# A change to a kernel

A Trainium2 kernel in raw Bass. Each change is traced through the code before it is run; then its result is given, and at the end why.

## The inputs

From the reference program:

~~~python
kernel_name = 'mk_macaron_d1_jaxref_r8_ff24c4'
~~~

The reference program's inputs, by name, type and shape:

~~~text
L0_attn_hidden_states: float32 [1, 2048, 256]
L0_attn_in_proj_w: float32 [256, 1344]
L0_attn_conv_w: float32 [768, 4]
L0_attn_conv_b: float32 [768]
L0_attn_A_log: float32 [64]
L0_attn_D: float32 [64]
L0_attn_dt_bias: float32 [64]
L0_attn_norm_w: float32 [512]
L0_attn_out_proj_w: float32 [512, 256]
L0_ffn_lut: float32 [16]
L0_ffn_gate_idx: int32 [688, 256]
L0_ffn_up_idx: int32 [688, 256]
L0_ffn_down_idx: int32 [256, 688]
~~~

## The kernel

This version passes the check below. Parts that the changes do not touch are left out, as marked.

~~~python
from contextlib import ExitStack
import concourse.bass as bass
from concourse import mybir
F32 = mybir.dt.float32
F32R = mybir.dt.float32r
I32 = mybir.dt.int32
ALU = mybir.AluOpType
ACT = mybir.ActivationFunctionType
P = 128
L = 2048
HID = 256
KC = HID // P
TILES = L // P
GT = 4
GROUPS = TILES // GT
GN = GT * P
FF = 688
FCH = 6
FLAST = FF - 5 * P
LUT = 16
INTER = 512
HEADS = 64
PD = INTER // HEADS
NS = 128
KCONV = 4
CONV = INTER + 2 * NS
PROJ = 2 * INTER + 2 * NS + HEADS
PCH = 11
# ... lines 29 to 31 left out
BLOCKS = L // Q
HG = 16
EPS = 1e-5
MUP_Z, MUP_X = 0.25, 0.5
GUC = 11
def split_mm(pe, out, w_hi, w_lo, x_hi, x_lo, start, stop):
# ... lines 38 to 44 stand in the diff
        gu_idx = sb("gu_idx", [P, GUC, HID], I32)
        dn_idx = sb("dn_idx", [P, 2, FF], I32)
        mask = [sb(f"mask{b}", [P, LUT, HID], F32R) for b in range(2)]
        lut = sb("lut_bc", [P, LUT])
        lut_h, lut_l = sb("lut_h", [P, LUT], F32R), sb("lut_l", [P, LUT], F32R)
        diag = sb("diag", [P, LUT, 2, P], F32R)
        win_raw = sb("win_raw", [P, KC, PROJ])
        wout_raw = sb("wout_raw", [P, 4, HID])
        bank = [ctx.enter_context(nc.psum_tensor(f"look{b}", [P, 2, 2, P], F32)) for b in range(2)]
        idx_pad, gate_in, up_in, mix_in, down_in, lut_in, x_in, small_in, win_in, wout_in = map(sem, (
            "idx_pad", "gate_in", "up_in", "mix_in", "down_in", "lut_in", "x_in", "small_in", "win_in", "wout_in"))
        lut_ok, diag_ok, mask_ok, prod_ok, evac_ok, zeroed, split_hi, wout_s, split_lo, ident_ok = map(sem, (
            "lut_ok", "diag_ok", "mask_ok", "prod_ok", "evac_ok", "zeroed", "split_hi", "wout_s", "split_lo",
            "ident_ok"))
# ... lines 59 to 76 stand in the diff
                sp.dma_start(T["conv_b"][:, :], A["conv_b"].rearrange("(k p) -> p k", p=P)).then_inc(small_in, 16)
                sp.dma_start(T["conv_w"][:, :, :], A["conv_w"].rearrange("(k p) j -> p k j", p=P)
                             ).then_inc(small_in, 16)
                for half in range(2):
                    r = slice(HEADS * half, HEADS * half + HEADS)
                    sp.dma_start(T["a_log"][r, :], A["A_log"].unsqueeze(1)).then_inc(small_in, 16)
                    sp.dma_start(T["dt_b"][r, :], A["dt_bias"].unsqueeze(1)).then_inc(small_in, 16)
                for hh in range(HG):
                    sp.dma_start(T["d_ch"][PD * hh:PD * hh + PD, :],
                                 A["D"].rearrange("(g h) -> h g", h=HG)[hh:hh + 1, :].broadcast_to([PD, 4])
                                 ).then_inc(small_in, 16)
            sp.wait_ge(x_in, 16)
            sp.wait_ge(small_in, 16 * (7 + HG))
        @block.gpsimd
        def _(pool):
            pool.memset(T["ident"][:, :], 0.0).then_inc(ident_ok, 1)
            pool.wait_ge(ident_ok, 1)
            pool.affine_select(out=T["ident"][:, :], in_=T["ident"][:, :], compare_op=ALU.not_equal, fill=1.0,
# ... lines 95 to 103 stand in the diff
                               ALU.subtract)
            pool.tensor_tensor(win[:, 1, :, PCH - 1, HEADS:P], win_raw[:, :, PROJ - HEADS:PROJ],
                               win[:, 0, :, PCH - 1, HEADS:P].bitcast(F32), ALU.subtract)
            pool.wait_ge(split_hi, 3)
            pool.tensor_tensor(wout[:, 1, :, :], wout_raw[:, :, :], wout[:, 0, :, :].bitcast(F32), ALU.subtract)
        @block.vector
        def _(dve):
# ... lines 111 to 116 left out
            for k in range(LUT):
                for hl, part in enumerate((lut_h, lut_l)):
                    dve.tensor_scalar(diag[:, k, hl, :], T["ident"][:, :], part[:, k:k + 1].bitcast(F32), None,
                                      ALU.mult).then_inc(diag_ok, 1)
            def masks(b, src, n, unit):
                dve.wait_ge(prod_ok, unit + 1)
                for k in range(LUT):
# ... lines 124 to 132 stand in the diff
            masks(0, gu_idx[:, GUC - 1, :], HID, GUC - 1)
# ... lines 134 to 148 stand in the diff
                for n, (dst, rows) in enumerate(squares):
# ... lines 150 to 156 stand in the diff
            evac(0, GUC - 1, [(wgu[:, :, kc, GUC - 1, :], P) for kc in range(KC)])
            act.wait_ge(zeroed, 2)
            for n, (m, _, _, fs) in enumerate(DOWN):
                evac((GUC + n) % 2, GUC + n, [(wd[0:rows, :, f, P * m:P * m + P], rows) for f, rows in fs])
            act.wait_ge(wout_in, 16)
            act.wait_ge(small_in, 16 * (7 + HG))
            for k in range(4):
                act.activation(wout_raw[:, k, :], wout_raw[:, k, :], ACT.Copy,
                               scale=T["norm_w"][:, k:k + 1]).then_inc(wout_s, 1)
            act.wait_ge(wout_s, 4)
            act.activation(wout[:, 0, :, :], wout_raw[:, :, :], ACT.Copy).then_inc(split_hi, 1)
        @block.tensor
        def _(pe):
            pe.wait_ge(diag_ok, 2 * LUT)
            def lookup(b, unit):
                pe.wait_ge(evac_ok, unit + 1)
                for n in range(2):
                    for k in range(LUT):
                        if n == 0 and k % 4 == 0:
                            pe.wait_ge(mask_ok, unit * LUT + k + 4)
# ... lines 177 to 190 stand in the diff
        self.mv = sb("mv", [P, GT, 2])
# ... lines 192 to 255 stand in the diff
        gate = [ps(f"gate{b}", [P, GN]) for b in range(2)]
        up = [ps(f"up{b}", [P, GN]) for b in range(2)]
        down = [ps(f"down{b}", [P, 2, HID]) for b in range(2)]
        gate_ok, up_ok, silu_ok, h_ok, h_hi, h_lo = map(sem, ("gate_ok", "up_ok", "silu_ok", "h_ok", "h_hi", "h_lo"))
        down_ok, res_ok, hz, stored = map(sem, ("down_ok", "res_ok", "hz", "stored"))
        wgu, wd, x_res = T["wgu"], T["wd"], T["x_res"]
        xflat = x_res[:, :, :].rearrange("p t c -> p (t c)")
        PAIRS = GT // 2
        block = ctx.enter_context(nc.Block())
        def rows(c):
# ... lines 266 to 276 stand in the diff
                    dve.wait_ge(silu_ok, g * FCH + c + 1)
                    if c < FCH - 1:
                        dve.wait_ge(up_ok, g * (FCH - 1) + c + 1)
                        other = up[c % 2][:, :]
                    else:
                        other = gate[c % 2][64:64 + r, :]
                    dve.tensor_tensor(h[0:r, :], sg[c % 2][0:r, :], other, ALU.mult).then_inc(h_ok, 1)
                    dve.wait_ge(h_hi, g * FCH + c + 1)
                    dve.tensor_tensor(hT[0:r, 1, c, :], h[0:r, :], hT[0:r, 0, c, :].bitcast(F32),
                                      ALU.subtract).then_inc(h_lo, 1)
                    if ahead and c == 0:
                        norm.dve_stats(dve, g + 1)
                    if ahead and c == 2:
                        norm.dve_xn(dve, g + 1)
                    dve.wait_ge(h_lo, g * FCH + c + 1)
                if ahead:
                    norm.dve_lo(dve, g + 1)
                for j in range(PAIRS):
                    dve.wait_ge(down_ok, g * PAIRS + j + 1)
# ... lines 296 to 312 stand in the diff
                    act.wait_ge(gate_ok, g * FCH + c + 1)
                    act.activation(sg[c % 2][0:r, :], gate[c % 2][0:r, :], ACT.Silu).then_inc(silu_ok, 1)
                    act.wait_ge(h_ok, g * FCH + c + 3)
# ... lines 316 to 327 stand in the diff
                    pe.wait_ge(h_ok, g * FCH + c + 1)
                    parts = [(gate[c % 2], c, gate_ok), (up[c % 2], 5 + c, up_ok)] if c < FCH - 1 \
                        else [(gate[c % 2], GUC - 1, gate_ok)]
                    for bank, wc, done in parts:
                        for kc in range(KC):
# ... lines 333 to 354 stand in the diff
                for name in ("wgu", "wd"):
                    chip = T[name][tuple([slice(None)] * len(T[name].shape))].bitcast(F32)
                    sp.dma_start(T[name + "_dram"], chip).then_inc(stored, 16)
                sp.wait_ge(stored, 32)
            else:
                dst = out[0].rearrange("(t p) c -> p t c", p=P)
                for g in range(GROUPS):
# ... lines 362 to 372 stand in the diff
        bank = [ctx.enter_context(nc.psum_tensor(f"pj{b}", [P, GN], F32)) for b in range(4)]
        mm_ok, ev_ok, carry_v, carry_p, tap_v, tap_p = map(sem, ("mm_ok", "ev_ok", "carry_v", "carry_p", "tap_v", "tap_p"))
        w_ok, prod_ok, seen = map(sem, ("w_ok", "prod_ok", "seen"))
        win, cv, zs = T["win"], T["cv"], T["zs"]
        cw, cb = T["conv_w"], T["conv_b"]
        ORDER = (10, 8, 9, 4, 5, 6, 7, 0, 1, 2, 3)
        V_CH, P_CH = (0, 1, 2, 3), (4, 5)
        EV_FREE = 3
        block = ctx.enter_context(nc.Block())
        def evacuated(g, place):
            return g * PCH + (place + 1 + EV_FREE)
        @block.vector
# ... lines 385 to 398 stand in the diff
                    dst = cv[:, c, bass.ds(g * GN, GN)]
                    for k in range(HALO):
                        if k:
                            dve.wait_ge(tap_v, g * (HALO * len(V_CH)) + n)
                        dve.scalar_tensor_tensor(dst, pre[:, c, k:k + GN], cw[:, c, k:k + 1], dst,
                                                 ALU.mult, ALU.add).then_inc(tap_v, 1)
# ... lines 405 to 412 stand in the diff
        @block.gpsimd
# ... lines 414 to 424 stand in the diff
                    after(ev_ok, evacuated(g, ORDER.index(4 + c)))
                    for k in range(HALO):
                        if n or j:
                            after(tap_p, g * (HALO * len(P_CH)) + n)
                        pool.tensor_scalar(prod[:, :], pre[:, c, k:k + GN], cw[:, c, k:k + 1], None,
                                           ALU.mult).then_inc(prod_ok, 1)
                        n += 1
                        after(prod_ok, g * (HALO * len(P_CH)) + n)
# ... lines 433 to 446 stand in the diff
                    src = bank[place % 4][:, :]
                    if c < 4:
                        act.activation(zs[:, c, bass.ds(g * GN, GN)], src, ACT.Silu, scale=MUP_Z).then_inc(ev_ok, 1)
                    elif c < 4 + XCH:
                        x = c - 4
                        if x in V_CH:
                            act.wait_ge(carry_v, g * len(V_CH) + V_CH.index(x) + 1)
                        else:
                            act.wait_ge(carry_p, g * len(P_CH) + P_CH.index(x) + 1)
                        act.activation(pre[:, x, HALO:HALO + GN], src, ACT.Copy)
                        act.activation(cv[:, x, bass.ds(g * GN, GN)], src, ACT.Identity, scale=cw[:, x, HALO:HALO + 1],
                                       bias=cb[:, x:x + 1]).then_inc(ev_ok, 1)
# ... lines 459 to 470 stand in the diff
                    last_user = place - 4 if place >= 4 else PCH - 4 + (place + 1) % 4 - PCH
                    pe.wait_ge(ev_ok, g * PCH + max(last_user + 1 + EV_FREE, 1))
                    for kc in range(KC):
# ... lines 474 to 480 stand in the diff
            over_groups(pe, body)
def build_decay(nc, T):
    with ExitStack() as ctx:
        sb = lambda n, s, d=F32: ctx.enter_context(nc.sbuf_tensor(n, s, d))
        sem = lambda n: ctx.enter_context(nc.semaphore(n))
        H = L // 2
# ... lines 487 to 489 left out
        A = sb("A_neg", [P, 1])
# ... lines 491 to 493 left out
        pt_dt = ctx.enter_context(nc.psum_tensor("pt_dt", [P, HT, 2, HEADS], F32))
        pt_cp = ctx.enter_context(nc.psum_tensor("pt_cp", [P, HT, 2, HEADS], F32))
        pt_d = ctx.enter_context(nc.psum_tensor("pt_d", [HB, P], F32))
        abs_ok, exp_ok, ln_ok, eA_ok, a_ok, u_ok, nd_ok, s_ok, dt_ok, A_ok = map(sem, (
            "abs_ok", "exp_ok", "ln_ok", "eA_ok", "a_ok", "u_ok", "nd_ok", "s_ok", "dt_ok", "A_ok"))
        a0_ok, az_ok, cp_ok, dend_ok, dendT_ok, zero_ok, dma_ok = map(sem, (
            "a0_ok", "az_ok", "cp_ok", "dend_ok", "dendT_ok", "zero_ok", "dma_ok"))
        tr_d, tr_dt, tr_cp = map(sem, ("tr_d", "tr_dt", "tr_cp"))
        halves = [(k, slice(HEADS * k, HEADS * k + HEADS)) for k in range(2)]
        raw = T["dt_raw"]
        block = ctx.enter_context(nc.Block())
        def store_a(eng, k, r):
            eng.wait_ge(az_ok, 1)
            eng.dma_start(T["a_dram"].rearrange("b h i -> h b i")[:, HB * k:HB * k + HB, :],
                          a[r, :].rearrange("h (b i) -> h b i", i=Q)).then_inc(dma_ok, 16)
        @block.vector
        def _(dve):
# ... lines 511 to 515 left out
            dve.tensor_scalar(A[:, :], eA[:, :], -1.0, None, ALU.mult).then_inc(A_ok, 1)
# ... lines 517 to 541 left out
        def _(act):
# ... lines 543 to 551 left out
            act.activation(a[:, :], dt[:, :], ACT.Exp, scale=A[:, 0:1]).then_inc(a_ok, 1)
            store_a(act, *halves[1])
            act.wait_ge(tr_dt, 1)
            act.activation(T["dt_tok"][:, :, :].rearrange("p (k t) h -> p k t h", k=2),
                           pt_dt[:, :, :, :].rearrange("p t k h -> p k t h"), ACT.Copy)
            act.wait_ge(tr_cp, 1)
            for b in range(NB // 2, NB):
                for q in range(4):
                    act.activation(
                        T["cp_g"][Q * q:Q * q + Q, :, b, :].rearrange("p (k t) h -> p k t h", k=2),
                        pt_cp[Q * b:Q * b + Q, :, :, HG * q:HG * q + HG].rearrange("p t k h -> p k t h"), ACT.Copy)
# ... lines 563 to 566 left out
        def _(pe):
            pe.wait_ge(dt_ok, 2)
            for t in range(HT):
                last = pe.transpose(pt_dt[:, t, :, :].rearrange("p k h -> p (k h)"), dt[:, P * t:P * t + P],
                                    T["ident"][:, :])
            last.then_inc(tr_dt, 1)
            pe.wait_ge(cp_ok, 1)
            for t in range(HT):
                last = pe.transpose(pt_cp[:, t, :, :].rearrange("p k h -> p (k h)"), cp[:, P * t:P * t + P],
                                    T["ident"][:, :])
            last.then_inc(tr_cp, 1)
# ... lines 578 to 580 left out
        def _(sp):
            store_a(sp, *halves[0])
            sp.wait_ge(dendT_ok, 1)
            sp.dma_start(T["dend_dram"].rearrange("(k b) h -> b k h", k=2),
                         dendT[:, :].rearrange("b (k h) -> b k h", k=2)).then_inc(dma_ok, 16)
            sp.wait_ge(dma_ok, 48)
def build_scan(nc, T):
    with ExitStack() as ctx:
        sb = lambda n, s, d=F32: ctx.enter_context(nc.sbuf_tensor(n, s, d))
        ps = lambda n, s: ctx.enter_context(nc.psum_tensor(n, s, F32))
        sem = lambda n: ctx.enter_context(nc.semaphore(n))
        HI = HEADS * Q
        d0 = [sb(f"d0_{b}", [P, HI]) for b in range(2)]
        dend = [sb(f"dend_{b}", [P, NB, HEADS]) for b in range(2)]
        eye_q = sb("eye_q", [P, HG * Q])
        lmat = sb("lmat", [P, HEADS, Q])
        mmat = sb("mmat", [P, HEADS, Q])
        xbd = sb("xbd", [P, HEADS, NB, PD])
        xT = [sb(f"xs_{b}", [P, 4, P]) for b in range(4)]
# ... lines 600 to 612 left out
        ytr, outp = ps("ytr", [P, NB, P]), ps("outp", [P, HID])
        names = ("scan_ok", "smul_ok", "xs_ok", "bc_ok", "tr_ok", "gs_ok", "bm_ok", "xdt_ok", "xbd_ok", "xr_ok",
                 "m_ok", "new_ok", "add_ok", "yint_ok", "intra_ok", "yi_ok", "y_ok", "ytr_ok", "yf_ok", "sq_ok",
                 "u_ok", "uhi_ok", "ulo_ok", "red_ok", "ss_ok", "ve_ok", "rs_ok", "out_ok", "res_ok", "set_ok",
                 "eye_ok")
        s = {n: sem("c_" + n) for n in names}
        d0_in = [sem(f"d0_in{b}") for b in range(2)]
        dend_in = [sem(f"dend_in{b}") for b in range(2)]
        loaded = sem("ffn_loaded")
        FREE = dict(scan_ok=2, smul_ok=8, m_ok=2, yint_ok=2, new_ok=4, intra_ok=1, xdt_ok=1, bm_ok=4, gs_ok=1,
                    add_ok=2, y_ok=1, yf_ok=16, res_ok=1, xbd_ok=4, ytr_ok=1, sq_ok=1, uhi_ok=1, ss_ok=1,
                    out_ok=1, u_ok=1, ulo_ok=1, red_ok=1, ve_ok=2)
        PER = dict(smul_ok=4, new_ok=4, bm_ok=4, add_ok=4, xbd_ok=4, yf_ok=4)
        cv, zs, x_res, wout = T["cv"], T["zs"], T["x_res"], T["wout"]
# ... lines 627 to 630 left out
        def count(name, tile, after=0, part=0):
            i, c = tile
            per = PER.get(name, 1)
            base = FREE.get(name, 0) + (part if part else per)
            return times((i, c + after), per) + base
        def wait(eng, name, tile, after=0, part=0):
            value = count(name, tile, after, part)
            if tile[0] is not None or value > 0:
                eng.wait_ge(s[name], value)
# ... lines 640 to 651 left out
        def _(sp):
            with sp.Fori(0, TILES // 4) as i:
                for c in range(4):
                    tile = (i, c)
                    wait(sp, "scan_ok", tile, -2)
                    for b in range(NB):
                        src = T["a_dram"].rearrange("b h i -> b (h i)")[bass.ds(i * 16 + c * 4 + b, 1), :]
                        sp.dma_start(d0[c % 2][Q * b:Q * b + Q, :], src.broadcast_to([Q, HI])).then_inc(d0_in[c % 2], 16)
                    wait(sp, "smul_ok", tile, -2)
                    src = T["dend_dram"].rearrange("(t b) h -> t (b h)", b=NB)[bass.ds(i * 4 + c, 1), :]
                    sp.dma_start(dend[c % 2][:, :, :].rearrange("p b h -> p (b h)"),
                                 src.broadcast_to([P, NB * HEADS])).then_inc(dend_in[c % 2], 16)
            wait(sp, "xs_ok", (None, TILES - 1))
            wait(sp, "bc_ok", (None, TILES - 1))
            for name in ("wgu", "wd"):
                chip = T[name][tuple([slice(None)] * len(T[name].shape))].bitcast(F32)
                sp.dma_start(chip, T[name + "_dram"]).then_inc(loaded, 16)
            sp.wait_ge(loaded, 32)
        @block.scalar
        def _(act):
# ... lines 672 to 677 left out
            def silus(n):
                tok = bass.ds(times(n, P), P)
                wait(act, "yf_ok", n, -4)
                act.activation(xT[n[1] % 4][:, :, :], cv[:, 0:4, tok], ACT.Silu).then_inc(s["xs_ok"], 1)
                wait(act, "yint_ok", n, -4)
                act.activation(bc[n[1] % 4][:, :, :], cv[:, 4:6, tok], ACT.Silu).then_inc(s["bc_ok"], 1)
            def step(c, i, do_a, do_b, do_c):
                a, z = (i, c), (i, c - 2)
                if do_a:
                    wait(act, "tr_ok", a)
                    wait(act, "m_ok", a, -2)
                    act.activation(gs[c % 2][:, :], BG[:, NS:NS + Q], ACT.Copy).then_inc(s["gs_ok"], 1)
                    wait(act, "new_ok", a, -2)
                    for b in range(NB):
                        r = slice(Q * b, Q * b + Q)
                        act.activation(bm[c % 2][r, b, :], BG[r, 0:NS], ACT.Copy).then_inc(s["bm_ok"], 1)
# ... lines 694 to 713 left out
        def _(dve):
# ... lines 715 to 730 left out
            def step(c, i, do_a, do_b, do_c):
                a, b_, z = (i, c), (i, c - 1), (i, c - 2)
                if do_a:
# ... lines 734 to 737 left out
                    dve.tensor_tensor(xdt[:, :].rearrange("p (h d) -> p h d", d=PD),
                                      X[:, :].rearrange("p (h d) -> p h d", d=PD),
                                      dt.unsqueeze(2).broadcast_to([P, HEADS, PD]), ALU.mult).then_inc(s["xdt_ok"], 1)
                if do_c:
# ... lines 742 to 752 left out
                    dve.tensor_tensor(u[:, :].rearrange("p (g t) -> p g t", g=4),
                                      yf[:, :].rearrange("p (g t) -> p g t", g=4),
                                      zs[:, :, bass.ds(times(z, P), P)], ALU.mult).then_inc(s["u_ok"], 1)
# ... lines 756 to 775 left out
                if do_c:
                    wait(dve, "ss_ok", z)
                    dve.tensor_scalar(ve[:, :], BG[:, NS + Q:NS + Q + 1], 1.0 / INTER, EPS, ALU.mult, ALU.add
                                      ).then_inc(s["ve_ok"], 1)
# ... lines 780 to 783 left out
                if do_a:
# ... lines 785 to 787 left out
                    dve.tensor_tensor(xr[:, :].rearrange("p (h d) -> p h d", d=PD),
                                      xdt[:, :].rearrange("p (h d) -> p h d", d=PD),
                                      lmat[:, :, Q - 1:Q].broadcast_to([P, HEADS, PD]), ALU.mult
                                      ).then_inc(s["xr_ok"], 1)
                if do_b:
                    wait(dve, "yint_ok", b_)
                    wait(dve, "ytr_ok", b_, -1)
                    cp = T["cp_g"][:, :, :, :].rearrange("p t b h -> p (t b h)")[:, bass.ds(times(b_, HEADS), HEADS)]
                    dve.tensor_tensor(y[:, :].rearrange("p (h d) -> p h d", d=PD),
                                      yint[:, :, :].rearrange("p b (h d) -> p (b h) d", d=PD),
                                      cp.unsqueeze(2).broadcast_to([P, HEADS, PD]), ALU.mult).then_inc(s["yi_ok"], 1)
# ... lines 799 to 802 left out
                if do_c:
                    wait(dve, "out_ok", z)
                    wait(dve, "rs_ok", z)
                    xt = x_res[:, :, :].rearrange("p t c -> p (t c)")[:, bass.ds(times(z, HID), HID)]
                    dve.scalar_tensor_tensor(xt, outp[:, :], rstd[:, 0:1], xt, ALU.mult, ALU.add
                                             ).then_inc(s["res_ok"], 1)
            pipeline(dve, step)
        @block.gpsimd
        def _(pool):
# ... lines 812 to 818 left out
            for b in range(NB):
                part = eye_q[Q * b:Q * b + Q, :].rearrange("p (h i) -> p h i", i=Q)
                ins = pool.affine_select(out=part, in_=part, compare_op=ALU.not_equal, fill=1.0, base=0,
                                         pattern=[[0, HG], [-1, Q]], channel_multiplier=1)
            ins.then_inc(s["eye_ok"], 1)
            def step(c, i, do_a, do_b, do_c):
                a, b_, z = (i, c), (i, c - 1), (i, c - 2)
                if do_b:
                    pool.wait_ge(dend_in[(c - 1) % 2], half(b_) * 16)
                    for b in range(NB):
                        wait(pool, "add_ok", b_, 0, b) if b else wait(pool, "add_ok", b_, -1)
                        src = s0[(c - 1) % 2][:, :] if b == 0 else s123[:, b - 1, :]
                        pool.tensor_tensor(tmp[:, :].rearrange("p (h d) -> p h d", d=PD),
                                           src.rearrange("p (h d) -> p h d", d=PD),
                                           dend[(c - 1) % 2][:, b, :].unsqueeze(2).broadcast_to([P, HEADS, PD]),
                                           ALU.mult).then_inc(s["smul_ok"], 1)
                if do_c:
                    wait(pool, "ve_ok", z)
                    wait(pool, "res_ok", z, -1)
                    pool.tensor_tensor(rstd[:, :], ve[:, :], T["m_half"][:, 0:1], ALU.pow).then_inc(s["rs_ok"], 1)
                if do_a:
# ... lines 840 to 842 left out
                    pool.tensor_tensor(mmat[:, :, :], lmat[:, :, :],
                                       gs[c % 2][:, :].unsqueeze(1).broadcast_to([P, HEADS, Q]), ALU.mult
# ... lines 845 to 847 left out
        def _(pe):
# ... lines 849 to 861 left out
            def step(c, i, do_a, do_b, do_c):
                a, b_, z = (i, c), (i, c - 1), (i, c - 2)
                if do_a:
                    wait(pe, "xs_ok", a)
                    wait(pe, "xdt_ok", a, -1)
                    for g in range(4):
                        pe.transpose(X[:, P * g:P * g + P], xT[c % 4][:, g, :], T["ident"][:, :])
# ... lines 869 to 871 left out
                    wait(pe, "ve_ok", a, -3)
                    pe.transpose(BG[:, 0:NS], bc[c % 4][:, 0, :], T["ident"][:, :])
                    for b in range(NB):
                        r = slice(Q * b, Q * b + Q)
# ... lines 876 to 910 left out
                if do_c:
                    wait(pe, "ulo_ok", z)
                    wait(pe, "res_ok", z, -1)
                    for k in range(4):
                        ins = split_mm(pe, outp[:, :], uh[:, 0, k, :], uh[:, 1, k, :], wout[:, 0, k, :],
# ... lines 916 to 918 left out
def build(nc, A, out):
    T = {}
    for name, shape, dt in (("a_dram", (BLOCKS, HEADS, Q), F32), ("dend_dram", (BLOCKS, HEADS), F32),
                            ("wgu_dram", (P, 2, KC, GUC, P), F32), ("wd_dram", (P, 2, FCH, HID), F32)):
        T[name] = nc.dram_tensor(name, shape, dt, kind="Internal").ap()
    with ExitStack() as base:
        def put(stack, *tensors, side="left"):
            for name, shape, *dt in tensors:
                T[name] = stack.enter_context(nc.sbuf_tensor(f"{name}_{len(T)}", shape, (dt or [F32])[0], side=side))
        put(base, ("x_res", [P, TILES, HID]), ("wout", [P, 2, 4, HID], F32R), ("ident", [P, P]), ("ones", [P, 1]),
            ("m_half", [P, GT]), ("norm_w", [P, 4]), ("conv_b", [P, XCH]), ("conv_w", [P, XCH, KCONV]),
# ... lines 930 to 954 stand in the diff
            down="L0_ffn_down_idx")
def kernel(**inputs):
    import numpy as _np
    import concourse.bacc as _bacc
    from concourse.bass_utils import run_bass_kernel_spmd as _run
    nc = _bacc.Bacc("TRN2", target_bir_lowering=False, num_devices=1)
    arrays, args = {}, {}
    for short, name in _INS.items():
        a = _np.ascontiguousarray(inputs[name])
        arrays[f"in_{short}"] = a
        args[short] = nc.dram_tensor(f"in_{short}", a.shape, mybir.dt.from_np(a.dtype), kind="ExternalInput").ap()
    out = nc.dram_tensor("out_0", (1, L, HID), F32, kind="ExternalOutput").ap()
    build(nc, args, out)
    return _run(nc, [arrays], core_ids=[0]).results[0]["out_0"]
~~~

## The check

Each version is built for the chip and then run in the instruction-level simulator with its race detector on. The run must end, and the outputs must be finite and agree with the reference within bounds. A version can fail by a data race, a semaphore race, a deadlock, NaN or inf, wrong values, a read of memory that it has not written, or a refusal by the build. The simulator fills memory that was never written with NaN and refuses most reads of bytes that still belong to an earlier tile.

## Change 1, to the kernel above

~~~diff
--- before.py
+++ after.py
@@ -38,7 +38,7 @@
     pe.matmul(out, w_hi, x_hi, start=start, stop=False)
     pe.matmul(out, w_hi, x_lo, start=False, stop=False)
     return pe.matmul(out, w_lo, x_hi, start=False, stop=stop)
-def build_weights(nc, T, A):
+def build_weights(nc, T, A, norm):
     with ExitStack() as ctx:
         sb = lambda n, s, d=F32: ctx.enter_context(nc.sbuf_tensor(n, s, d))
         sem = lambda n: ctx.enter_context(nc.semaphore(n))
@@ -59,18 +59,23 @@
         win, wout, wgu, wd = T["win"], T["wout"], T["wgu"], T["wd"]
         DOWN = [(m, 2 * P * j, min(2 * P, FF - 2 * P * j), [(f, min(P, FF - P * f)) for f in (2 * j, 2 * j + 1)])
                 for m in range(2) for j in range(FCH // 2)]
+        x0_in, half_ok, *first_in = map(sem, ("x0_in", "half_ok", "first_in0", "first_in1"))
+        x_in_dram = A["x"][0].rearrange("(t p) c -> p t c", p=P)
         block = ctx.enter_context(nc.Block())
         @block.sync
         def _(sp):
             sp.dma_start(lut[:, :], A["lut"].unsqueeze(0).broadcast_to([P, LUT])).then_inc(lut_in, 16)
-            sp.dma_start(gu_idx[:, 0:5, :], A["gate"][0:5 * P, :].rearrange("(c p) h -> p c h", p=P)
+            for c in range(2):
+                sp.dma_start(gu_idx[:, c, :], A["gate"][c * P:c * P + P, :]).then_inc(first_in[c], 16)
+            sp.dma_start(gu_idx[:, 2:5, :], A["gate"][2 * P:5 * P, :].rearrange("(c p) h -> p c h", p=P)
                          ).then_inc(gate_in, 16)
+            sp.dma_start(T["x_res"][:, 0:GT, :], x_in_dram[:, 0:GT, :]).then_inc(x0_in, 16)
             sp.wait_ge(idx_pad, 1)
             sp.dma_start(gu_idx[0:FLAST, 10, :], A["gate"][5 * P:FF, :]).then_inc(mix_in, 16)
             sp.dma_start(gu_idx[64:64 + FLAST, 10, :], A["up"][5 * P:FF, :]).then_inc(mix_in, 16)
             sp.dma_start(dn_idx[:, :, :], A["down"].rearrange("(c p) f -> p c f", p=P)).then_inc(down_in, 16)
             sp.dma_start(win_raw[:, :, :], A["in_w"].rearrange("(k p) n -> p k n", p=P)).then_inc(win_in, 16)
-            sp.dma_start(T["x_res"][:, :, :], A["x"][0].rearrange("(t p) c -> p t c", p=P)).then_inc(x_in, 16)
+            sp.dma_start(T["x_res"][:, GT:, :], x_in_dram[:, GT:, :]).then_inc(x_in, 16)
             sp.dma_start(wout_raw[:, :, :], A["out_w"].rearrange("(k p) n -> p k n", p=P)).then_inc(wout_in, 16)
             with nc.allow_non_contiguous_dma(reason="per-channel vectors, small"):
                 sp.dma_start(T["norm_w"][:, :], A["norm_w"].rearrange("(k p) -> p k", p=P)).then_inc(small_in, 16)
@@ -95,9 +100,11 @@
                                base=0, pattern=[[-1, P]], channel_multiplier=1).then_inc(ident_ok, 1)
             pool.memset(gu_idx[:, GUC - 1, :], LUT).then_inc(idx_pad, 1)
             pool.memset(T["ones"][:, :], 1.0)
-            pool.memset(T["m_half"][:, :], -0.5)
+            pool.memset(T["m_half"][:, :], -0.5).then_inc(half_ok, 1)
             for hl in range(2):
                 pool.memset(wd[:, hl, FCH - 1, :].bitcast(F32), 0.0).then_inc(zeroed, 1)
+            pool.wait_ge(half_ok, 1)
+            norm.pool_rstd(pool, 0)
             pool.wait_ge(split_hi, 2)
             pool.tensor_tensor(win[:, 1, :, :, :].rearrange("p k c n -> p k (c n)")[:, :, 0:PROJ], win_raw[:, :, :],
                                win[:, 0, :, :, :].rearrange("p k c n -> p k (c n)")[:, :, 0:PROJ].bitcast(F32),
@@ -124,9 +131,16 @@
                     dve.tensor_scalar(mask[b][:, k, 0:n], src, float(k), None, ALU.is_equal).then_inc(mask_ok, 1)
             dve.sem_inc(prod_ok, 2)
             gu = gu_idx[:, :, :].rearrange("p c h -> p (c h)")
+            for unit in range(2):
+                dve.wait_ge(first_in[unit], 16)
+                masks(unit, gu_idx[:, unit, :], HID, unit)
             dve.wait_ge(gate_in, 16)
             dve.wait_ge(up_in, 16)
-            with dve.Fori(0, GUC // 2) as i:
+            dve.wait_ge(x0_in, 16)
+            norm.dve_start(dve)
+            norm.dve_stats(dve, 0)
+            norm.dve_xn(dve, 0)
+            with dve.Fori(1, GUC // 2) as i:
                 for b in range(2):
                     masks(b, gu[:, bass.ds(i * (2 * HID) + b * HID, HID)], HID, i * 2 + b)
             dve.wait_ge(mix_in, 32)
@@ -134,15 +148,17 @@
             dve.wait_ge(down_in, 16)
             for n, (m, f0, cols, _) in enumerate(DOWN):
                 masks((GUC + n) % 2, dn_idx[:, m, f0:f0 + cols], cols, GUC + n)
+            norm.dve_lo(dve, 0)
         @block.scalar
         def _(act):
             act.dma_start(gu_idx[:, 5:10, :], A["up"][0:5 * P, :].rearrange("(c p) h -> p c h", p=P)
                           ).then_inc(up_in, 16)
-            act.wait_ge(win_in, 16)
-            act.activation(win[:, 0, :, :, :].rearrange("p k c n -> p k (c n)")[:, :, 0:PROJ], win_raw[:, :, :],
-                           ACT.Copy).then_inc(split_hi, 1)
-            act.activation(win[:, 0, :, PCH - 1, HEADS:P], win_raw[:, :, PROJ - HEADS:PROJ], ACT.Copy
-                           ).then_inc(split_hi, 1)
+            def win_hi():
+                act.wait_ge(win_in, 16)
+                act.activation(win[:, 0, :, :, :].rearrange("p k c n -> p k (c n)")[:, :, 0:PROJ], win_raw[:, :, :],
+                               ACT.Copy).then_inc(split_hi, 1)
+                act.activation(win[:, 0, :, PCH - 1, HEADS:P], win_raw[:, :, PROJ - HEADS:PROJ], ACT.Copy
+                               ).then_inc(split_hi, 1)
             act.sem_inc(evac_ok, 2)
             def evac(b, unit, squares):
                 act.wait_ge(prod_ok, unit + 3)
@@ -150,7 +166,11 @@
                     ins = act.activation(dst, bank[b][0:rows, n, :, :], ACT.Copy)
                 ins.then_inc(evac_ok, 1)
             gu = wgu[:, :, :, :, :].rearrange("p l k c n -> p l k (c n)")
-            with act.Fori(0, GUC // 2) as i:
+            for unit in range(2):
+                evac(unit, unit, [(wgu[:, :, kc, unit, :], P) for kc in range(KC)])
+            norm.act_hi(act, 0)
+            win_hi()
+            with act.Fori(1, GUC // 2) as i:
                 for b in range(2):
                     cols = bass.ds(i * (2 * P) + b * P, P)
                     evac(b, i * 2 + b, [(gu[:, :, kc, cols], P) for kc in range(KC)])
@@ -177,14 +197,17 @@
                         ins = pe.matmul(bank[b][:, n, :, :], mask[b][:, k, P * n:P * n + P], diag[:, k, :, :],
                                         start=k == 0, stop=k == LUT - 1)
                 ins.then_inc(prod_ok, 1)
-            with pe.Fori(0, GUC // 2) as i:
+            for unit in range(2):
+                lookup(unit, unit)
+            norm.pe_transpose(pe, 0)
+            with pe.Fori(1, GUC // 2) as i:
                 for b in range(2):
                     lookup(b, i * 2 + b)
             for unit in range(GUC - 1, GUC + len(DOWN)):
                 lookup(unit % 2, unit)
 class Norm:
-    def __init__(self, nc, ctx, T, tag):
-        sb = lambda n, s, d=F32: ctx.enter_context(nc.sbuf_tensor(tag + n, s, d))
+    def __init__(self, nc, ctx, T, tag, side="left"):
+        sb = lambda n, s, d=F32: ctx.enter_context(nc.sbuf_tensor(tag + n, s, d, side=side))
         sem = lambda n: ctx.enter_context(nc.semaphore(tag + n))
         self.T = T
         self.stats = sb("stats", [P, GT, 6])
@@ -192,64 +215,68 @@
         self.ve = sb("ve", [P, GT])
         self.rstd = sb("rstd", [P, GT])
         self.xn = sb("xn", [P, GT, HID])
-        self.xT = sb("xT", [P, 2, KC, GN], F32R)
+        self.xT = sb("xT", [P, 2, KC, L], F32R)
+        self.base = 0
         self.pt = [ctx.enter_context(nc.psum_tensor(f"{tag}pt{k}", [P, GN], F32)) for k in range(KC)]
         self.stat_ok, self.mv_ok, self.ve_ok, self.rstd_ok = map(sem, ("stat_ok", "mv_ok", "ve_ok", "rstd_ok"))
         self.xn_ok, self.pt_ok, self.hi_ok, self.lo_ok = map(sem, ("xn_ok", "pt_ok", "hi_ok", "lo_ok"))
         self.stat_seen = sem("stat_seen")
     def rows(self, g, t):
+        g = g % GROUPS if isinstance(g, int) else g
         x = self.T["x_res"][:, :, :].rearrange("p t c -> p (t c)")
         return x[:, bass.ds(g * (GT * HID) + t * HID, HID)]
+    def tokens(self, g):
+        return bass.ds((g % GROUPS if isinstance(g, int) else g) * GN, GN)
     def dve_start(self, dve):
         dve.sem_inc(self.lo_ok, KC)
         dve.sem_inc(self.pt_ok, 1)
     def dve_stats(self, dve, g):
         for t in range(GT):
             dve.bn_stats(self.stats[:, t, :], self.rows(g, t)).then_inc(self.stat_ok, 1)
-        dve.wait_ge(self.stat_ok, g * GT + GT)
+        dve.wait_ge(self.stat_ok, (g + self.base) * GT + GT)
         dve.sem_inc(self.stat_seen, 1)
         for t in range(GT):
             dve.bn_aggr(self.mv[:, t, :], self.stats[:, t, :]).then_inc(self.mv_ok, 1)
-        dve.wait_ge(self.mv_ok, g * GT + GT)
+        dve.wait_ge(self.mv_ok, (g + self.base) * GT + GT)
         dve.tensor_scalar(self.ve[:, :], self.mv[:, :, 1], EPS, None, ALU.add).then_inc(self.ve_ok, 1)
     def pool_rstd(self, pool, g):
-        pool.wait_ge(self.ve_ok, g + 1)
+        pool.wait_ge(self.ve_ok, g + self.base + 1)
         pool.tensor_tensor(self.rstd[:, :], self.ve[:, :], self.T["m_half"][:, 0:GT], ALU.pow).then_inc(self.rstd_ok, 1)
     def dve_xn(self, dve, g):
-        dve.wait_ge(self.rstd_ok, g + 1)
-        dve.wait_ge(self.pt_ok, g + 1)
+        dve.wait_ge(self.rstd_ok, g + self.base + 1)
+        dve.wait_ge(self.pt_ok, g + self.base + 1)
         for t in range(GT):
             dve.tensor_scalar(self.xn[:, t, :], self.rows(g, t), self.mv[:, t, 0:1], self.rstd[:, t:t + 1],
                               ALU.subtract, ALU.mult).then_inc(self.xn_ok, 1)
     def pe_transpose(self, pe, g):
-        pe.wait_ge(self.xn_ok, g * GT + GT)
-        pe.wait_ge(self.lo_ok, g * KC + KC)
+        pe.wait_ge(self.xn_ok, (g + self.base) * GT + GT)
+        pe.wait_ge(self.lo_ok, (g + self.base) * KC + KC)
         for kc in range(KC):
             for t in range(GT):
                 last = pe.transpose(self.pt[kc][:, P * t:P * t + P], self.xn[:, t, P * kc:P * kc + P],
                                     self.T["ident"][:, :])
         last.then_inc(self.pt_ok, 1)
     def act_hi(self, act, g):
-        act.wait_ge(self.pt_ok, g + 2)
+        act.wait_ge(self.pt_ok, g + self.base + 2)
         for kc in range(KC):
-            act.activation(self.xT[:, 0, kc, :], self.pt[kc][:, :], ACT.Copy).then_inc(self.hi_ok, 1)
+            act.activation(self.xT[:, 0, kc, self.tokens(g)], self.pt[kc][:, :], ACT.Copy).then_inc(self.hi_ok, 1)
     def dve_lo(self, dve, g):
         for kc in range(KC):
-            dve.wait_ge(self.hi_ok, g * KC + kc + 1)
-            dve.tensor_tensor(self.xT[:, 1, kc, :], self.pt[kc][:, :], self.xT[:, 0, kc, :].bitcast(F32),
+            dve.wait_ge(self.hi_ok, (g + self.base) * KC + kc + 1)
+            dve.tensor_tensor(self.xT[:, 1, kc, self.tokens(g)], self.pt[kc][:, :], self.xT[:, 0, kc, self.tokens(g)].bitcast(F32),
                               ALU.subtract).then_inc(self.lo_ok, 1)
     def pe_ready(self, pe, g, kc):
-        pe.wait_ge(self.lo_ok, g * KC + kc + 1 + KC)
-def over_groups(eng, body):
+        pe.wait_ge(self.lo_ok, (g + self.base) * KC + kc + 1 + KC)
+def over_groups(eng, body, last_too=False):
     with eng.Fori(0, GROUPS - 1) as g:
         body(g, True)
-    body(GROUPS - 1, False)
-def build_ffn(nc, T, tag, out=None):
+    body(GROUPS - 1, last_too)
+def build_ffn(nc, T, tag, norm, out=None):
     with ExitStack() as ctx:
         sb = lambda n, s, d=F32: ctx.enter_context(nc.sbuf_tensor(tag + n, s, d))
         ps = lambda n, s: ctx.enter_context(nc.psum_tensor(tag + n, s, F32))
         sem = lambda n: ctx.enter_context(nc.semaphore(tag + n))
-        norm = Norm(nc, ctx, T, tag)
+        first = out is None
         hT = sb("hT", [P, 2, FCH, GN], F32R)
         sg = [sb(f"sg{b}", [P, GN]) for b in range(2)]
         h = sb("h", [P, GN])
@@ -266,11 +293,12 @@
             return P if c < FCH - 1 else FLAST
         @block.vector
         def _(dve):
-            norm.dve_start(dve)
             dve.sem_inc(h_ok, 2)
-            norm.dve_stats(dve, 0)
-            norm.dve_xn(dve, 0)
-            norm.dve_lo(dve, 0)
+            if not first:
+                norm.dve_start(dve)
+                norm.dve_stats(dve, 0)
+                norm.dve_xn(dve, 0)
+                norm.dve_lo(dve, 0)
             def body(g, ahead):
                 for c in range(FCH):
                     r = rows(c)
@@ -296,17 +324,22 @@
                     xt = xflat[:, bass.ds(g * (GT * HID) + j * (2 * HID), 2 * HID)]
                     dve.scalar_tensor_tensor(xt, down[j][:, :, :].rearrange("p t c -> p (t c)"), 0.5, xt,
                                              ALU.mult, ALU.add).then_inc(res_ok, 1)
-            over_groups(dve, body)
+            over_groups(dve, body, first)
         @block.gpsimd
         def _(pool):
             pool.memset(hT[:, 0, FCH - 1, :].bitcast(F32), 0.0).then_inc(hz, 1)
             pool.memset(hT[:, 1, FCH - 1, :].bitcast(F32), 0.0).then_inc(hz, 1)
-            with pool.Fori(0, GROUPS) as g:
-                norm.pool_rstd(pool, g)
+            if not first:
+                norm.pool_rstd(pool, 0)
+            with pool.Fori(0, GROUPS - 1) as g:
+                norm.pool_rstd(pool, g + 1)
+            if first:
+                norm.pool_rstd(pool, GROUPS)
         @block.scalar
         def _(act):
             act.wait_ge(hz, 2)
-            norm.act_hi(act, 0)
+            if not first:
+                norm.act_hi(act, 0)
             def body(g, ahead):
                 for c in range(FCH):
                     r = rows(c)
@@ -316,12 +349,13 @@
                     act.activation(hT[0:r, 0, c, :], h[0:r, :], ACT.Copy).then_inc(h_hi, 1)
                 if ahead:
                     norm.act_hi(act, g + 1)
-            over_groups(act, body)
+            over_groups(act, body, first)
         @block.tensor
         def _(pe):
             pe.sem_inc(res_ok, PAIRS)
             pe.wait_ge(hz, 2)
-            norm.pe_transpose(pe, 0)
+            if not first:
+                norm.pe_transpose(pe, 0)
             x_hi, x_lo = norm.xT[:, 0], norm.xT[:, 1]
             def body(g, ahead):
                 for c in range(FCH):
@@ -333,22 +367,26 @@
                             if wc == 0:
                                 norm.pe_ready(pe, g, kc)
                             last = split_mm(pe, bank[:, :], wgu[:, 0, kc, wc, :], wgu[:, 1, kc, wc, :],
-                                            x_hi[:, kc, :], x_lo[:, kc, :], kc == 0, kc == KC - 1)
+                                            x_hi[:, kc, norm.tokens(g)], x_lo[:, kc, norm.tokens(g)],
+                                            kc == 0, kc == KC - 1)
                         last.then_inc(done, 1)
                 if ahead:
                     norm.pe_transpose(pe, g + 1)
-                for t in range(GT):
-                    if t % 2 == 0:
-                        pe.wait_ge(res_ok, g * PAIRS + t // 2 + 1)
-                    for c in range(FCH):
-                        if t == 0:
+                LASTC = (FCH - 1,)
+                parts = ((0, 0, range(FCH - 1)), (1, 0, range(FCH - 1)), (0, 0, LASTC), (0, 1, range(FCH)),
+                         (1, 0, LASTC), (1, 1, range(FCH)))
+                for n, (j, t, chunks) in enumerate(parts):
+                    if n < PAIRS:
+                        pe.wait_ge(res_ok, g * PAIRS + j + 1)
+                    tok = slice(P * (2 * j + t), P * (2 * j + t) + P)
+                    for c in chunks:
+                        if n == 0 or n == 2:
                             pe.wait_ge(h_lo, g * FCH + c + 1)
-                        last = split_mm(pe, down[t // 2][:, t % 2, :], hT[:, 0, c, P * t:P * t + P],
-                                        hT[:, 1, c, P * t:P * t + P], wd[:, 0, c, :], wd[:, 1, c, :],
-                                        c == 0, c == FCH - 1)
-                    if t % 2:
+                        last = split_mm(pe, down[j][:, t, :], hT[:, 0, c, tok], hT[:, 1, c, tok],
+                                        wd[:, 0, c, :], wd[:, 1, c, :], c == 0, c == FCH - 1)
+                    if t:
                         last.then_inc(down_ok, 1)
-            over_groups(pe, body)
+            over_groups(pe, body, first)
         @block.sync
         def _(sp):
             if out is None:
@@ -362,11 +400,11 @@
                     sp.wait_ge(res_ok, (g + 2) * PAIRS)
                     sp.dma_start(dst[:, g * GT:g * GT + GT, :], x_res[:, g * GT:g * GT + GT, :]).then_inc(stored, 16)
                 sp.wait_ge(stored, 16 * GROUPS)
-def build_in_proj(nc, T):
+def build_in_proj(nc, T, norm):
     with ExitStack() as ctx:
         sb = lambda n, s, d=F32: ctx.enter_context(nc.sbuf_tensor(n, s, d))
         sem = lambda n: ctx.enter_context(nc.semaphore(n))
-        norm = Norm(nc, ctx, T, "m_")
+        norm.base = GROUPS
         HALO = KCONV - 1
         pre = sb("pre", [P, XCH, HALO + GN])
         prod = sb("prod", [P, GN])
@@ -385,14 +423,11 @@
         def _(dve):
             dve.tensor_scalar(cw[:, :, :], cw[:, :, :], MUP_X, None, ALU.mult).then_inc(w_ok, 1)
             dve.memset(pre[:, 0:len(V_CH), 0:HALO], 0.0).then_inc(carry_v, len(V_CH))
-            norm.dve_start(dve)
-            norm.dve_stats(dve, 0)
-            norm.dve_xn(dve, 0)
-            norm.dve_lo(dve, 0)
             dve.wait_ge(w_ok, 1)
             def body(g, ahead):
                 if ahead:
                     norm.dve_stats(dve, g + 1)
+                    norm.dve_xn(dve, g + 1)
                 n = 0
                 for c in V_CH:
                     dve.wait_ge(ev_ok, evacuated(g, ORDER.index(4 + c)))
@@ -405,8 +440,6 @@
                         n += 1
                     dve.wait_ge(tap_v, g * (HALO * len(V_CH)) + n)
                     dve.tensor_copy(pre[:, c, 0:HALO], pre[:, c, GN:GN + HALO]).then_inc(carry_v, 1)
-                    if ahead and c == 0:
-                        norm.dve_xn(dve, g + 1)
                 if ahead:
                     norm.dve_lo(dve, g + 1)
             over_groups(dve, body)
@@ -414,11 +447,12 @@
         def _(pool):
             pool.memset(pre[:, len(V_CH):XCH, 0:HALO], 0.0).then_inc(carry_p, len(P_CH))
             pool.wait_ge(w_ok, 1)
-            norm.pool_rstd(pool, 0)
             def after(sem, value):
                 pool.wait_ge(sem, value)
                 pool.sem_inc(seen, 1)
             def body(g, ahead):
+                if ahead:
+                    norm.pool_rstd(pool, g + 1)
                 n = 0
                 for j, c in enumerate(P_CH):
                     dst = cv[:, c, bass.ds(g * GN, GN)]
@@ -433,14 +467,11 @@
                         pool.tensor_tensor(dst, dst, prod[:, :], ALU.add).then_inc(tap_p, 1)
                     after(tap_p, g * (HALO * len(P_CH)) + n)
                     pool.tensor_copy(pre[:, c, 0:HALO], pre[:, c, GN:GN + HALO]).then_inc(carry_p, 1)
-                    if ahead and j == 0:
-                        norm.pool_rstd(pool, g + 1)
             over_groups(pool, body)
         @block.scalar
         def _(act):
             act.sem_inc(ev_ok, EV_FREE)
             act.wait_ge(w_ok, 1)
-            norm.act_hi(act, 0)
             def body(g, ahead):
                 for place, c in enumerate(ORDER):
                     act.wait_ge(mm_ok, g * PCH + place + 1)
@@ -459,12 +490,11 @@
                     else:
                         act.activation(T["dt_raw"][:, bass.ds(g * GN, GN)], src, ACT.Identity,
                                        bias=T["dt_b"][:, 0:1]).then_inc(ev_ok, 1)
-                if ahead:
-                    norm.act_hi(act, g + 1)
+                    if ahead and place == 8:
+                        norm.act_hi(act, g + 1)
             over_groups(act, body)
         @block.tensor
         def _(pe):
-            norm.pe_transpose(pe, 0)
             x_hi, x_lo = norm.xT[:, 0], norm.xT[:, 1]
             def body(g, ahead):
                 for place, c in enumerate(ORDER):
@@ -474,7 +504,7 @@
                         if place == 0:
                             norm.pe_ready(pe, g, kc)
                         last = split_mm(pe, bank[place % 4][:, :], win[:, 0, kc, c, :], win[:, 1, kc, c, :],
-                                        x_hi[:, kc, :], x_lo[:, kc, :], kc == 0, kc == KC - 1)
+                                        x_hi[:, kc, norm.tokens(g)], x_lo[:, kc, norm.tokens(g)], kc == 0, kc == KC - 1)
                     last.then_inc(mm_ok, 1)
                     if ahead and place == 6:
                         norm.pe_transpose(pe, g + 1)
@@ -930,25 +960,26 @@
             ("a_log", [P, 1]), ("dt_b", [P, 1]), ("d_ch", [P, 4]))
         ffn_w = (("wgu", [P, 2, KC, GUC, P], F32R), ("wd", [P, 2, FCH, HID], F32R))
         with ExitStack() as win_s:
+            norm = Norm(nc, win_s, T, "n1_", side="right")
             put(win_s, ("win", [P, 2, KC, PCH, P], F32R), side="right")
             with ExitStack() as ffn1:
                 put(ffn1, *ffn_w)
-                build_weights(nc, T, A)
-                build_ffn(nc, T, "f1_")
+                build_weights(nc, T, A, norm)
+                build_ffn(nc, T, "f1_", norm)
             mamba = ExitStack()
             put(mamba, ("cv", [P, XCH, L]), ("zs", [P, 4, L]), ("dt_tok", [P, TILES, HEADS]),
                 ("cp_g", [P, TILES, NB, HG]))
             raw = ExitStack()
             put(raw, ("dt_raw", [P, L]))
-            build_in_proj(nc, T)
+            build_in_proj(nc, T, norm)
         build_decay(nc, T)
         raw.close()
         build_scan(nc, T)
         mamba.close()
         with ExitStack() as ffn2:
             for name, shape, dt in ffn_w:
-                again = ffn2.enter_context(nc.sbuf_tensor(name + "_again", shape, dt))
-            build_ffn(nc, T, "f2_", out)
+                ffn2.enter_context(nc.sbuf_tensor(name + "_again", shape, dt))
+            build_ffn(nc, T, "f2_", Norm(nc, ffn2, T, "n2_"), out)
 _INS = dict(x="L0_attn_hidden_states", in_w="L0_attn_in_proj_w", conv_w="L0_attn_conv_w", conv_b="L0_attn_conv_b",
             A_log="L0_attn_A_log", D="L0_attn_D", dt_bias="L0_attn_dt_bias", norm_w="L0_attn_norm_w",
             out_w="L0_attn_out_proj_w", lut="L0_ffn_lut", gate="L0_ffn_gate_idx", up="L0_ffn_up_idx",
~~~

### Trace

1. Hunks in order.
 - `build_weights` takes `norm`; adds sems `x0_in`, `half_ok`, `first_in0/1`.
 - SP: gate chunks 0 and 1 get their own DMAs, 2:5 stays on `gate_in`; `x_res` is split into 0:GT and GT:.
 - Pool: `half_ok`, `pool_rstd(0)` ahead of the `win` low parts.
 - DVE, ACT and PE: units 0 and 1 peeled, norm group 0 inserted, loops start at 1; `win_hi` moves later.
 - `Norm`: `side`, `base`, `xT` over L columns, `tokens`, modulo in `rows`.
 - `over_groups` gains `last_too`; FFN1 skips its norm prologue and also norms group 4, which is group 0 for the projection.
 - FFN down matmuls reordered over `down[j][:, t, :]`.
 - `build_in_proj`: base 4, prologue removed, rstd/xn/hi moved.
 - `build`: one Norm in `win_s` on the right, a second in `ffn2`.

2. Does SBUF hold? Weights phase, bytes per partition: base about 25,300; wgu 22,528; wd 12,288; win 22,528; norm 32,768 + 4,096 + about 200; gu_idx 11,264; dn_idx 5,504; masks 32,768; diag 16,384; win_raw 10,752; wout_raw 4,096; lut 192. The sum is about 200,700. Projection phase: 25,300 + 37,100 + 22,528 + cv 49,152 + zs 32,768 + dt_tok and cp_g 8,192 + dt_raw 8,192 + pre 12,360 + prod 2,048 is about 197,600. The limit is about 208 KiB, so more than 5 KiB remains in both. FFN1 is smaller.

3. PSUM: weights 2 + pt 2; FFN gate 2 + up 2 + down 2 + pt 2 = 8 banks exactly; projection 4 + 2. All fit. The right stack closes win before norm. `wgu` still starts directly after base on the left, and `wgu_again` does too, so the handle reused by the second FFN names the same bytes.

4. DMA counts. `masks(unit, gu_idx[:, unit, :], ...)` follows `wait_ge(first_in[unit], 16)`, one DMA per semaphore. `gate_in` has one DMA and a wait of 16. Chunks 2 to 9 are read after `gate_in` and `up_in`. `x_res` group 0 is read after `x0_in`; the rest is covered by `sp.wait_ge(x_in, 16)` before the block ends. No partial count can satisfy a wait.

5. Weights phase by hand. `prod_ok` starts at 2: masks unit 0 wait 1, unit 1 wait 2. PE lookups 0 and 1 wait `evac_ok` 1 and 2 (preset 2), giving `prod_ok` 3 and 4. ACT evacuates at 3 and 4. DVE sets `lo_ok` 2 and `pt_ok` 1, then stats: `stat_ok` 4, `mv_ok` 4, `ve_ok` 1. Pool, past `half_ok`, gives `rstd_ok` 1. xn gives `xn_ok` 4. PE transposes (`lo_ok` 2 held), `pt_ok` 2; ACT gives `hi_ok` 2. Unit 2: masks wait `prod_ok` 3, lookup waits `evac_ok` 3, evac waits `prod_ok` 5. The last, `dve_lo`, makes `lo_ok` 4.

6. Could the inserts form a cycle? Pool waits for `ve_ok` before `split_hi`; DVE reaches the stats needing only DMAs and two lookups, and Pool's `idx_pad`, `ident_ok` and `zeroed` work lies earlier. ACT waits for `pt_ok` before `win_hi`; PE needs only xn. SP waits only for `idx_pad`. No edge runs back.

7. Who orders `ident` for the PE transpose? PE waits `diag_ok` 32, and those DVE ops read `ident`. DVE's own wait on `ident_ok` is in lines left out, but the diag reads are unchanged. pt banks: ACT reads pt[0], pt[1]; DVE reads pt[kc] only after `hi_ok` kc+1, so no bank is shared at one time.

8. FFN1 counts. g=0: `pe_ready` waits `lo_ok` 3 and 4, and 4 is present. Group 1: `dve_xn` waits `rstd_ok` 2 and `pt_ok` 2, transpose waits `xn_ok` 8, `lo_ok` 4. Middle g=1: group 2 transpose `lo_ok` 6. Last g=3, `ahead` true: stats wait 20, `ve_ok` 5; Pool loop gives groups 1 to 3 and then `pool_rstd(pool, GROUPS)` waits 5. Transpose waits `xn_ok` 20, `lo_ok` 10 (2 + 8); ACT waits `pt_ok` 6 (1 + 5). All meet.

9. Does group 4 read `x_res` group 0 after its residual? `rows(4, t)` becomes group 0. DVE wrote it at g=0 with `res_ok`; at g=1 PE waits `res_ok` 3 and 4 before the down matmuls, and DVE waits `down_ok` before leaving g=1. The write has therefore completed before g=3. The overwritten `xT` columns 0:512 were last read by PE at g=0, before the `pt_ok` that ACT waits for.

10. Single copies of `stats`, `mv`, `rstd`, `xn`: `dve_lo(g)` waits on `hi_ok`, which follows `pt_ok` and `xn_ok`, so reads of `mv` and `rstd` are over before `dve_stats(g+1)`. `xn` is rewritten after `pt_ok`. In the weights phase `dve_lo(0)` ends the DVE stream, before group 1.

11. Down order. down[0] t=0 chunks 0..4 with start at c=0; then down[1] t=0 likewise; then chunk 5 into down[0] t=0. Does another start clear its bits? By the Trainium skill's PSUM page a first_mm clears the whole bank; between them only down[1] was started, another bank. down[0] t=1 starts after t=0 ended. The same holds for down[1]. `h_lo` is waited for c 0..4 at n=0 and c=5 at n=2. `res_ok` j=0 and j=1 are waited at n=0 and 1. `down_ok` rises after (0,1) and (1,1), each bank complete. hT reuse is guarded: DVE makes the next h only after both `down_ok`, the last PE read.

12. Projection, base 4. g=0: `pe_ready` 11, 12, present from FFN1. Group 1: `stat_ok` 24, `ve_ok` 6, `pt_ok` 6, `xn_ok` 24, `lo_ok` 12, ACT `pt_ok` 7, `hi_ok` 11 and 12. The last norm, g=2, asks `lo_ok` 16, which is 12 + 4. These match. FFN2 has a fresh Norm with base 0 and runs the prologue; Pool does group 0 then 1..3.

13. Projection cycle check. DVE stats and xn at body start need Pool's rstd, now also at body start. Pool's previous body needs only evacuations and `tap_p`. PE transposes after place 6; ACT's `act_hi` after place 8 follows matmul 8, which PE issues after the transpose. PE places 9 and 10 need earlier evacuations, and `dve_lo` ends the DVE body. There is no cycle. The tap semaphores are unchanged, and halo reads still pass through `carry_v` (`carry_p` for Pool's channels) to ACT to `ev_ok`.

14. New operands: the matmul moving slice `x_hi[:, kc, norm.tokens(g)]` is 512 contiguous fp32, legal at one bank of output. Its offset is a loop register; at int g it is constant. The Trainium skill does not say how many registers this costs, a remaining build doubt.

15. Forecast: no fault was found. The riskiest access is the group-4 read of `x_res` group 0 inside FFN1, closed by `pe.wait_ge(res_ok, g * PAIRS + j + 1)` with DVE's wait on `down_ok`. The version should pass.

Verdict before the run: it passes the check (chance of passing: 86 in 100).

### Result

The version passed the check.

## Why change 1 passed

A near version failed with a semaphore race:

~~~text
SemaphoreRace: DVE (I-152) waits for semaphore $110 gate_in >= 32, which can be met by SP (I-53) (incremented it to 16), SP (I-54) (incremented it to 32) and also by SP (I-56) (incremented it to 64), SP (I-57) (incremented it to 80): on hardware the wait may pass after either.
~~~

From that version to this one (the hunks that bear on the fault; one other is left out):

~~~diff
--- before.py
+++ after.py
@@ -60,5 +60,5 @@
         DOWN = [(m, 2 * P * j, min(2 * P, FF - 2 * P * j), [(f, min(P, FF - P * f)) for f in (2 * j, 2 * j + 1)])
                 for m in range(2) for j in range(FCH // 2)]
-        x0_in = sem("x0_in")
+        x0_in, half_ok, *first_in = map(sem, ("x0_in", "half_ok", "first_in0", "first_in1"))
         x_in_dram = A["x"][0].rearrange("(t p) c -> p t c", p=P)
         block = ctx.enter_context(nc.Block())
@@ -66,6 +66,8 @@
         def _(sp):
             sp.dma_start(lut[:, :], A["lut"].unsqueeze(0).broadcast_to([P, LUT])).then_inc(lut_in, 16)
-            for c in range(5):
-                sp.dma_start(gu_idx[:, c, :], A["gate"][c * P:c * P + P, :]).then_inc(gate_in, 16)
+            for c in range(2):
+                sp.dma_start(gu_idx[:, c, :], A["gate"][c * P:c * P + P, :]).then_inc(first_in[c], 16)
+            sp.dma_start(gu_idx[:, 2:5, :], A["gate"][2 * P:5 * P, :].rearrange("(c p) h -> p c h", p=P)
+                         ).then_inc(gate_in, 16)
             sp.dma_start(T["x_res"][:, 0:GT, :], x_in_dram[:, 0:GT, :]).then_inc(x0_in, 16)
             sp.wait_ge(idx_pad, 1)
@@ -130,7 +133,7 @@
             gu = gu_idx[:, :, :].rearrange("p c h -> p (c h)")
             for unit in range(2):
-                dve.wait_ge(gate_in, 16 * 2)
+                dve.wait_ge(first_in[unit], 16)
                 masks(unit, gu_idx[:, unit, :], HID, unit)
-            dve.wait_ge(gate_in, 16 * 5)
+            dve.wait_ge(gate_in, 16)
             dve.wait_ge(up_in, 16)
             dve.wait_ge(x0_in, 16)
@@ -370,14 +373,18 @@
                 if ahead:
                     norm.pe_transpose(pe, g + 1)
-                for j in range(PAIRS):
-                    pe.wait_ge(res_ok, g * PAIRS + j + 1)
-                    for t, chunks in ((0, range(FCH - 1)), (1, range(FCH - 1)), (0, (FCH - 1,)), (1, (FCH - 1,))):
-                        tok = slice(P * (2 * j + t), P * (2 * j + t) + P)
-                        for c in chunks:
-                            if j == 0 and t == 0:
-                                pe.wait_ge(h_lo, g * FCH + c + 1)
-                            last = split_mm(pe, down[j][:, t, :], hT[:, 0, c, tok], hT[:, 1, c, tok],
-                                            wd[:, 0, c, :], wd[:, 1, c, :], c == 0, c == FCH - 1)
-                    last.then_inc(down_ok, 1)
+                LASTC = (FCH - 1,)
+                parts = ((0, 0, range(FCH - 1)), (1, 0, range(FCH - 1)), (0, 0, LASTC), (0, 1, range(FCH)),
+                         (1, 0, LASTC), (1, 1, range(FCH)))
+                for n, (j, t, chunks) in enumerate(parts):
+                    if n < PAIRS:
+                        pe.wait_ge(res_ok, g * PAIRS + j + 1)
+                    tok = slice(P * (2 * j + t), P * (2 * j + t) + P)
+                    for c in chunks:
+                        if n == 0 or n == 2:
+                            pe.wait_ge(h_lo, g * FCH + c + 1)
+                        last = split_mm(pe, down[j][:, t, :], hT[:, 0, c, tok], hT[:, 1, c, tok],
+                                        wd[:, 0, c, :], wd[:, 1, c, :], c == 0, c == FCH - 1)
+                    if t:
+                        last.then_inc(down_ok, 1)
             over_groups(pe, body, first)
         @block.sync
~~~

In the near version five gate DMAs all did `.then_inc(gate_in, 16)`, and DVE waited `gate_in` at `16 * 2`. The message says 32 can be met by I-53 and I-54, but also by I-56 and I-57. The Trainium skill's DMA page gives the rule: DMAs in flight finish independently, so a shared count does not say which chunk landed. On a chip the masks could then read a chunk too early.

This version gives chunks 0 and 1 `first_in[c]`, with one DMA and one `dve.wait_ge(first_in[unit], 16)` each. Chunks 2 to 4 come in one DMA on `gate_in`, waited at 16. Each wait needs the full increment of one DMA.

The down sums could also have broken. The near version's order put t=1's start in bank `down[j]` while t=0 still lacked chunk 5. By the PSUM page that start clears the bank's bits, so chunk 5 would overwrite t=0's sum (not run; the race stopped first). Here `parts` runs `(1, 0, range(FCH - 1))` in the other bank, then `(0, 0, LASTC)`, and only then `(0, 1, range(FCH))`. One group is open per bank.

The trace in hindsight. The forecast was right. Steps 4 and 11 decided the two points above: one DMA on each of `first_in[0]`, `first_in[1]` and `gate_in`, and one open group per bank.

Step 6 is false at "needing only DMAs and two lookups": `dve.sem_inc(prod_ok, 2)` already meets the mask waits of 1 and 2, so no lookup is needed. Its "SP waits only for `idx_pad`" is false: SP also waits `x_in` and `small_in`, met by its own DMAs. Its "PE needs only xn" is false too: `pe_transpose` also waits `lo_ok`, preset in `dve_start`, and PE's two lookups before it wait for `diag_ok` and `mask_ok`, which DVE raises before xn, and for `evac_ok`, which ACT presets. Step 13 is false at "only evacuations and `tap_p`": Pool also waits on `prod_ok`, from its own multiply. The no-cycle findings survive.

Step 7 rested partly on left-out `ident_ok` lines. The pass settles step 14's register doubt for the build; it shows nothing about chip timing.

To carry over. When one DMA is split so that work can start on its first pieces, check that each early wait has a semaphore fed by that piece alone, or that every increment the wait does not count is ordered after the wait or after the increments it counts. When matmul chunks are reordered, check that no start falls in a bank and quadrant whose other sum is still open.
